# A change to a kernel

A Trainium2 kernel in raw Bass. Each change is traced through the code before it is run; then its result is given, and at the end why.

## The inputs

From the reference program:

~~~python
kernel_name = 'mk_conv_attn_hybrid_d4_conv_nchw512_r4_017889'
~~~

The reference program's inputs, by name, type and shape:

~~~text
x: float32 [8, 128, 16, 16]
L0_conv_Wq: float32 [16, 128]
L0_conv_bq: float32 [16]
L0_conv_Wk: float32 [16, 128]
L0_conv_bk: float32 [16]
L0_conv_Wv: float32 [128, 128]
L0_conv_bv: float32 [128]
L0_conv_gamma: float32 [1]
L0_conv_Wf: float32 [128, 128]
L0_conv_bn_w: float32 [128]
L0_conv_bn_b: float32 [128]
L0_conv_bn_mean: float32 [128]
L0_conv_bn_var: float32 [128]
L1_conv_Wq: float32 [64, 128]
L1_conv_bq: float32 [64]
L1_conv_Wk: float32 [64, 128]
L1_conv_bk: float32 [64]
L1_conv_Wv: float32 [128, 128]
L1_conv_bv: float32 [128]
L1_conv_Ws: float32 [16, 128]
L1_conv_bs: float32 [16]
L1_conv_We: float32 [16, 128]
L1_conv_be: float32 [16]
L2_attn_Wq: float32 [128, 128]
L2_attn_bq: float32 [128]
L2_attn_Wk: float32 [128, 128]
L2_attn_bk: float32 [128]
L2_attn_Wv: float32 [128, 128]
L2_attn_bv: float32 [128]
L2_attn_Wo: float32 [128, 128]
L2_attn_bo: float32 [128]
L2_ffn_gate_w: float32 [128, 8]
L2_ffn_gate_b: float32 [8]
L2_ffn_w1: float32 [8, 128, 512]
L2_ffn_b1: float32 [8, 512]
L2_ffn_w2: float32 [8, 512, 128]
L2_ffn_b2: float32 [8, 128]
L3_attn_Wq: float32 [128, 128]
L3_attn_Wkv: float32 [128, 256]
L3_attn_Wo: float32 [128, 128]
L3_attn_bo: float32 [128]
L3_ffn_router_w: float32 [128, 8]
L3_ffn_w1: float32 [8, 128, 256]
L3_ffn_w2: float32 [8, 256, 128]
L3_ffn_w3: float32 [8, 128, 256]
~~~

## The kernel

This version passes the check below. Parts that the changes do not touch are left out, as marked.

~~~python
from contextlib import ExitStack
import numpy as np
import concourse.bass as bass
from concourse import mybir
F32 = mybir.dt.float32
F32R = mybir.dt.float32r
BF16 = mybir.dt.bfloat16
ALU = mybir.AluOpType
ACT = mybir.ActivationFunctionType
AX = mybir.AxisListType
P = 128
B = 8
N = 256
S = N // P
T = B * N
H, DH = 8, 16
KD = 16
QK1 = 64
E = 8
TOPK = 2
F2 = 512
F3 = 256
CH = 512
NCH = T // CH
BLK = B * P
FREE_W = 2
FREE_ACC = 2
FREE_H = 3
FREE_Y = NCH + 1
BN_EPS = 1e-5
LN_EPS = 1e-5
PACK = [
# ... lines 33 to 40 left out
AT = {}
# ... lines 42 to 45 left out
NPACK = _at
class Chain:
    def __init__(self, engine, sem):
        self.engine, self.sem, self.base, self.n, self.total = engine, sem, None, 0, 0
    def done(self, ins):
        ins.then_inc(self.sem, 1)
        self.n += 1
        return ins
    def wait(self):
        if self.base is None:
            self.engine.wait_ge(self.sem, self.total + self.n)
        else:
            self.engine.wait_ge(self.sem, self.base + self.n)
    def loop(self, i, per):
        self.total += self.n
        self.base, self.n, self.per = i * per + self.total, 0, per
# ... lines 62 to 65 left out
def build(nc, a, out):
    ctx = ExitStack()
    with ctx:
        def sb(name, shape, dt=F32):
            return ctx.enter_context(nc.sbuf_tensor(name, shape, dt))
        def sem(name):
            return ctx.enter_context(nc.semaphore(name))
        ps = ctx.enter_context(nc.psum_tensor("ps", [P, 8, CH], F32))
        def psb(bank):
            return ps[:, bank, :].bitcast(BF16)
        w = sb("w", [P, NPACK])
        def wc(name, lo=0, hi=None, rows=P):
            x, y = AT[name]
            return w[0:rows, x + lo:(y if hi is None else x + hi)]
# ... lines 80 to 88 left out
        lnT = sb("lnT", [P, S, BLK])
        xH = sb("xH", [P, T], F32R)
        xL = sb("xL", [P, T], F32R)
        acc = sb("acc", [P, T])
        gd = nc.dram_tensor("gates_scratch", [2, E, T], F32, kind="Internal").ap()
        wb2 = sb("wb2", [P, B, 2 * P])
        bb2 = sb("bb2", [P, B, 3 * P])
        room = ExitStack()
        def own(name, shape, dt=F32):
            return room.enter_context(nc.sbuf_tensor(name, shape, dt))
# ... lines 99 to 127 left out
        chv, chp = Chain(None, dve_s), Chain(None, pool_s)
# ... lines 129 to 137 left out
        def _(sp):
            early = AT["bias1"][1]
            sp.dma_start(w[:, 0:early], a["pack"][:, 0:early]).then_inc(s_w, 16)
            def images_in(p, i):
                sp.dma_start(xs[:, p, :].rearrange("c (b n) -> c b n", b=2),
                             a["x"][bass.ds(2 * i, 2)].rearrange("b c n -> c b n")).then_inc(m[f"xs{p}"], 16)
            images_in(0, 0)
            images_in(1, 1)
            sp.dma_start(w[:, early:], a["pack"][:, early:]).then_inc(s_w2, 16)
            for p in range(2):
                sp.wait_ge(m["fp"], p + 1)
                images_in(p, 2 + p)
        @block.gpsimd
        def _(pool):
            chp.engine = pool
            chp.done(pool.memset(halfs[:], -0.5))
            pool.wait_ge(s_w, 16)
            chp.done(pool.tensor_scalar(bn_s[:], wc("bn_var"), BN_EPS, None, ALU.add))
            chp.wait()
            chp.done(pool.tensor_tensor(bn_inv[:], bn_s[:], halfs[:, 0:1], ALU.pow))
            chp.wait()
            pool.tensor_tensor(bn_s[:], wc("bn_w"), bn_inv[:], ALU.mult).then_inc(s_set_p, 1)
            pool.wait_ge(s_w2, 16)
            for dst, plain, swapped in ((wb2, "Wqkv2", "Wqk2r"), (bb2, "bqkv2", "bqk2r")):
                for i, (c_, s_) in enumerate((("cosq", "sinq"), ("cosk", "sink"))):
                    def heads(name):
                        return wc(name, i * P, (i + 1) * P).rearrange("p (h d) -> p h d", h=H)[:, None].to_broadcast([P, B, H, DH])
                    def angle(name):
                        return wc(name).rearrange("p (b d) -> p b d", b=B)[:, :, None].to_broadcast([P, B, H, DH])
                    o = dst[:, :, i * P:(i + 1) * P].rearrange("p b (h d) -> p b h d", h=H)
                    turned = rtmp[:].rearrange("p b (h d) -> p b h d", h=H)
                    chp.done(pool.tensor_tensor(o, heads(plain), angle(c_), ALU.mult))
                    chp.done(pool.tensor_tensor(turned, heads(swapped), angle(s_), ALU.mult))
                    chp.wait()
                    chp.done(pool.tensor_tensor(o, o, turned, ALU.add))
                    chp.wait()
            chp.done(pool.tensor_copy(bb2[:, :, 2 * P:], wc("bqkv2", 2 * P, 3 * P)[:, None].to_broadcast([P, B, P])))
            chp.wait()
            pool.memset(acc[:], 0.0).then_inc(s_rot, 1)
# ... lines 177 to 246 left out
        def _(act):
            act.wait_ge(s_set_v, 3)
            act.preload_act_table(ACT.Exp)
            def values(p, i):
                act.wait_ge(m["vtp"], i + 1)
                act.activation(vT0[:, p], bank(p, 2).rearrange("p (a b) -> p a b", a=4), ACT.Copy).then_inc(m["vt0"], 1)
            def exponentials(p, i):
                act.wait_ge(m["nm"], i + 1)
                for c in range(4):
                    act.activation(A0[:, p, c, :], bank(p, c // 2)[:, (c % 2) * N:(c % 2 + 1) * N], ACT.Exp,
                                   bias=nm0[:, p, c:c + 1], accum_out=sm0[:, p, c:c + 1]).then_inc(m["ex"], 1)
            def copy(p, i):
                act.wait_ge(m["atp"], 2 * i + 1)
                act.activation(AT0[:, p, 0:2, :], bank(p, 2).rearrange("p (a b) -> p a b", a=2), ACT.Copy).then_inc(m["at0a"], 1)
            def norm_relu(p, i):
                act.wait_ge(m["fp"], i + 1)
                act.activation(x1[:, p, :], bank(p, 0), ACT.Relu, bias=bn_t[:], scale=bn_s[:]).then_inc(m["x1"], 1)
            def keys1(p, i):
                act.wait_ge(m["kep"], i + 1)
                act.activation(ke1[:, p, :], bank(p, 0)[0:KD], ACT.Identity, bias=wc("be1", rows=KD)).then_inc(m["ke"], 1)
            def gate_exp(p, i):
                act.wait_ge(m["z"], i + 1)
                act.activation(g1[:, p, :], g1[:, p, :], ACT.Exp, scale=-1.0 / QK1).then_inc(m["ez"], 1)
            def exponentials1(p, i):
                act.wait_ge(m["nm1"], i + 1)
                for b in range(2):
                    act.activation(a1[:, p, b, :], bank(p, 1)[:, b * KD:(b + 1) * KD], ACT.Exp, bias=nm1[:, p, b:b + 1],
                                   accum_out=sm1[:, p, b:b + 1]).then_inc(m["ex1"], 1)
            with act.Fori(0, 2) as j:
                in_step((values, exponentials, copy, norm_relu, gate_exp, keys1, exponentials1), j)
# ... lines 277 to 295 left out
            def normalise(p, i):
                dve.wait_ge(m["ex"], 4 * i + 4)
                chv.done(dve.reciprocal(sm0[:, p, :], sm0[:, p, :]))
                chv.wait()
                dve.tensor_tensor(A0[:, p], A0[:, p], sm0[:, p, :, None].to_broadcast([P, 4, N]), ALU.mult).then_inc(m["an"], 1)
# ... lines 301 to 357 left out
        def ln_variance(dve, ch, s):
            ch.wait()
            dve.tensor_scalar(var[:, s, :], mv[:, s, :, 1], LN_EPS, None, ALU.add).then_inc(ln["var"], 1)
        def ln_pool(pool, n, s):
            pool.wait_ge(ln["var"], S * n + s + 1)
            pool.tensor_tensor(rstd[:, s, :], var[:, s, :], halfs[:], ALU.pow).then_inc(ln["rst"], 1)
        def ln_apply(dve, n, s):
            dve.wait_ge(ln["rst"], S * n + s + 1)
            for b in range(B):
                k = dve.tensor_scalar(xc[:, s, b, :], t[:, s, b, :], mv[:, s, b, 0:1], rstd[:, s, b:b + 1], ALU.subtract, ALU.mult)
            k.then_inc(ln["nrm"], 1)
        def add_bias(pool, n, name, done):
            for s in range(S):
                pool.wait_ge(ln["nrm"], S * n + s + 1)
                ts = t[:, s]
                pool.tensor_tensor(ts, ts, wc(name)[:, None].to_broadcast([P, B, P]), ALU.add).then_inc(done, 1)
        def flat(banks):
            return banks.rearrange("p a b -> p (a b)")
# ... lines 376 to 387 left out
        POOLS, PES = (1, 3, 4, 6, 7), (0, 2, 5)
# ... lines 389 to 398 left out
        def _(pool):
            for s in range(S):
                ln_pool(pool, 0, s)
            used = []
            for s in range(S):
                for which, (product, ready, count) in enumerate(((multiplied, "qkv", 2), (weighted, "pn", 1))):
                    pool.wait_ge(m2[ready], count * (s + 1))
                    for q in POOLS:
                        if len(used) >= 2:
                            pool.wait_ge(m2["red"], red_after(*used[-2]))
                        product(pool, s, q, prp[:, len(used) % 2]).then_inc(m2["pp"], 1)
                        used.append((s, which, q))
                    if s == 0 and which == 0:
                        add_bias(pool, 0, "bo2", m2["tbo"])
            ln_pool(pool, 1, 0)
        @block2.scalar
        def _(act):
            act.preload_act_table(ACT.Exp)
            ln_copies(act, 0, m2["ltp"], m2["lt"])
            for s in range(S):
                act.wait_ge(m2["ep"], s + 1)
                act.activation(sc2[:, s], sc2[:, s], ACT.Exp).then_inc(m2["e"], 1)
                act.wait_ge(m2["otp"], s + 1)
                act.activation(oT2[:, s, :], flat(ps[:, OTB2[s]:OTB2[s] + 2, :]), ACT.Copy).then_inc(m2["ot"], 1)
        @block2.tensor
        def _(pe):
            for s in range(S):
                ln_transposes(pe, 0, m2["ltp"], s)
            pe.wait_ge(s_rot, 1)
            for s in range(S):
                for g in range(2):
                    if s == 0:
                        pe.wait_ge(m2["lt"], 2 if g else 1)
                    else:
                        pe.wait_ge(m2["qkv"], g + 1)
                    for b in range(4):
                        i = 4 * g + b
                        lhsT, o = lnT[:, s, i * P:(i + 1) * P], ps[:, 4 * (1 - g) + b, :]
                        pe.matmul(o[:, 0:2 * P], lhsT, wb2[:, i, :], start=True, stop=True)
                        x = pe.matmul(o[:, 2 * P:3 * P], lhsT, wc("Wqkv2", 2 * P, 3 * P), start=True, stop=True)
                    x.then_inc(m2["qp"], 1)
            pe.wait_ge(m2["qkv"], 4)
            for s in range(S):
                for i, q in enumerate(PES):
                    pe.wait_ge(m2["pd"], len(PES) * s + i + 1)
                    o = ps[:, OTB2[s] + q // 4, (q % 4) * P:(q % 4 + 1) * P]
                    for k in range(B):
                        x = pe.matmul(o, prd[:, i % 2, k, :], ident, start=k == 0, stop=k == B - 1)
                    x.then_inc(m2["pred"], 1)
                pe.wait_ge(m2["red"], red_after(s, 1, B - 1))
                for q in range(B):
                    if q not in PES:
                        x = pe.transpose(ps[:, OTB2[s] + q // 4, (q % 4) * P:(q % 4 + 1) * P], o2[:, s, q, :], ident)
                x.then_inc(m2["otp"], 1)
                pe.wait_ge(m2["ot"], s + 1)
                for b in range(B):
                    x = pe.matmul(ps[:, FB2[s] + b // 4, (b % 4) * P:(b % 4 + 1) * P], oT2[:, s, b * P:(b + 1) * P], wc("Wo2"),
                                  start=True, stop=True)
                x.then_inc(m2["op"], 1)
        @block2.vector
        def _(dve):
# ... lines 460 to 492 left out
            def centre(s):
                dve.wait_ge(m2["red"], red_after(s, 0, B - 1))
                sc = sc2[:, s]
                chv.done(dve.tensor_reduce(mx2[:, s], sc.rearrange("p q k h -> p q h k"), AX.X, ALU.max))
                chv.wait()
                dve.tensor_tensor(sc, sc, mx2[:, s][:, :, None].to_broadcast([P, B, B, H]), ALU.subtract).then_inc(m2["ep"], 1)
            def normalise(s):
                dve.wait_ge(m2["e"], s + 1)
                chv.done(dve.tensor_reduce(mx2[:, s], sc2[:, s].rearrange("p q k h -> p q h k"), AX.X, ALU.add))
                chv.wait()
                chv.done(dve.reciprocal(mx2[:, s], mx2[:, s]))
                chv.wait()
                dve.tensor_tensor(sc2[:, s], sc2[:, s], mx2[:, s][:, :, None].to_broadcast([P, B, B, H]), ALU.mult).then_inc(m2["pn"], 1)
                dve.wait_ge(m2["pn"], s + 1)
            def add(s):
                dve.wait_ge(m2["op"], s + 1)
                dve.wait_ge(m2["tbo"], s + 1)
                ts = t[:, s]
                dve.tensor_tensor(ts, ts, ps[:, FB2[s]:FB2[s] + 2, :].rearrange("p a (b c) -> p (a b) c", c=P), ALU.add).then_inc(m2["done"], 1)
# ... lines 512 to 533 left out
            ln_apply(dve, 1, 0)
            add(1)
        gs = {n: sem("gate_" + n) for n in "ltp lt xl lgp ep e g gp gT st".split()}
        def gate_feature_major(xT, s):
            return xT[:].rearrange("p (b s n) -> p b s n", b=B, s=S)[:, :, s, :]
        def experts(layer, w_in, n_up, hid, gate_w, gate_b):
            hc = hid // P
# ... lines 541 to 543 left out
            R = S * B
# ... lines 545 to 553 left out
            G = own(f"G_{layer}", [P, 2, T])
# ... lines 555 to 558 left out
            def rounds(engine):
                for k in range(2 * NCH):
                    yield 0, k, False
                with engine.Fori(1, E // 2 - 1) as j:
                    for k in range(2 * NCH):
                        yield j, k, False
                for k in range(2 * NCH):
                    yield E // 2 - 1, k, True
# ... lines 567 to 572 left out
            def _(sp):
                def weights(j, p):
                    sp.wait_ge(z["split"], 2 * j + p + 1)
                    sp.dma_start(wraw[:, p, :], w_in[bass.ds(2 * j + p, 1)].rearrange("e p n -> p (e n)")).then_inc(zw[p][0], 16)
                def gates(j, p):
                    e = 2 * j + p
                    sp.wait_ge(z["yg"], NCH * e + 1)
                    for a_half in range(2):
                        c = slice(a_half * T // 2, (a_half + 1) * T // 2)
                        sp.dma_start(G[:, p, c], gd[layer][bass.ds(e, 1), c].to_broadcast([P, T // 2])).then_inc(zw[p][1 + a_half], 16)
                weights(0, 0)
                weights(0, 1)
                for s in range(S):
                    sp.wait_ge(gs["gT"], S * layer + s + 1)
                    sp.dma_start(gd[layer].rearrange("e (b s n) -> e b s n", b=B, s=S)[:, :, s, :],
                                 gT[:, s, :].rearrange("e (b n) -> e b n", b=B)).then_inc(gs["st"], 16)
                sp.wait_ge(gs["st"], 16 * S * (layer + 1))
                gates(0, 0)
                gates(0, 1)
                with sp.Fori(1, E // 2) as j:
                    for p in range(2):
                        weights(j, p)
                        gates(j, p)
                if layer == 1:
                    for c in range(NCH):
                        sp.wait_ge(z["acc"], (E - 1) * NCH + c + 1 + FREE_ACC)
                        sp.dma_start(out.rearrange("b c n -> c b n")[:, 2 * c:2 * c + 2, :],
                                     acc[:, c * CH:(c + 1) * CH].rearrange("c (b n) -> c b n", b=2)).then_inc(fin["st"], 16)
                    sp.wait_ge(fin["st"], 16 * NCH)
            @blk.gpsimd
            def _(pool):
                pool.sem_inc(z["split"], FREE_W)
                chp.engine = pool
                chp.done(pool.memset(cmp[:], 0.0))
                for s in range(S):
                    if layer == 1 or s == 1:
                        ln_pool(pool, nn, s)
                pool.sem_inc(z["acc"], FREE_ACC)
                def lower(j, p):
                    pool.wait_ge(z["wH"], 2 * j + p + 1)
                    pool.tensor_tensor(wL[:, p, 0:wcols], wraw[:, p, 0:wcols], wH[:, p, 0:wcols].bitcast(F32), ALU.subtract).then_inc(z["split"], 1)
                lower(0, 0)
                if layer == 1:
                    pool.wait_ge(fin["done"], NCH)
                for j, k, last in rounds(pool):
                    if k == 1:
                        lower(j, 1)
                    if k == NCH + 1 and not last:
                        lower(j + 1, 0)
                    c = k % NCH
                    pool.wait_ge(z["yg"], 2 * NCH * j + k + 1 + FREE_Y)
                    pool.tensor_tensor(acc[:, c * CH:(c + 1) * CH], acc[:, c * CH:(c + 1) * CH], yg[:, k % 2, :], ALU.add).then_inc(z["acc"], 1)
            @blk.scalar
            def _(act):
                act.preload_act_table(ACT.Exp)
                if layer == 1:
                    for c in range(NCH):
                        act.wait_ge(fin["tp"], c + 1)
                        act.activation(acc[:, c * CH:(c + 1) * CH], ps[:, 4 + c, :], ACT.Copy).then_inc(fin["done"], 1)
                for s in range(S):
                    act.wait_ge(gs["ltp"], S * layer + s + 1)
                    act.activation(lnT[:, s, :], flat(ps[:, 2 * s:2 * s + 2, :]), ACT.Copy).then_inc(gs["lt"], 1)
                act.wait_ge(gs["ep"], layer + 1)
                act.activation(pg[:], lg[:], ACT.Exp).then_inc(gs["e"], 1)
                act.preload_act_table(ACT.Gelu if layer == 0 else ACT.Silu)
                for j, k, last in rounds(act):
                    item = 2 * NCH * j + k
                    act.wait_ge(z["hl"], 2 * (item - 1) + FREE_H)
                    for h in range(hc):
                        act.wait_ge(z["hp"], item * hc + h + 1)
                        if layer == 0:
                            act.activation(hraw[:, k % 2, h, :], ps[:, h, :], ACT.Gelu,
                                           bias=bias[:, k // NCH, h:h + 1]).then_inc(z["act"], 1)
                        else:
                            act.activation(hraw[:, k % 2, h, :], ps[:, 2 * h, :], ACT.Silu).then_inc(z["act"], 1)
                    if layer == 1:
                        act.wait_ge(z["yp"], item - 1 + FREE_Y)
                        for h in range(hc):
                            act.wait_ge(z["hm"], item * hc + h + 1)
                            act.activation(hH[:, k % 2, h, :], hraw[:, k % 2, h, :], ACT.Copy).then_inc(z["hH"], 1)
                    if isinstance(j, int) and item == 0:
                        for s in range(S):
                            act.wait_ge(gs["gp"], S * layer + s + 1)
                            act.activation(gT[:, s, :].rearrange("p (a b) -> p a b", a=2), ps[0:E, 4 + 2 * s:6 + 2 * s, :], ACT.Copy).then_inc(gs["gT"], 1)
            @blk.tensor
            def _(pe):
                if layer == 1:
                    for c in range(NCH):
                        for i in range(4):
                            x = pe.transpose(ps[:, 4 + c, i * P:(i + 1) * P], t[:, i % 2, 2 * c + i // 2, :], ident)
                        x.then_inc(fin["tp"], 1)
                LGB = 6
                for s in range(S):
# ... lines 666 to 730 left out
            def _(dve):
                chv.engine = dve
                half = hc // 2
                def upper(j, p):
                    dve.wait_ge(zw[p][0], 16 * (j + 1))
                    if not isinstance(j, int) or j > 0:
                        dve.wait_ge(z["yp"], NCH * (2 * j + p - 1) + FREE_Y)
                    if layer == 0:
                        dve.tensor_copy(bias[:, p, :], wraw[:, p, wcols:])
                    dve.tensor_copy(wH[:, p, 0:wcols], wraw[:, p, 0:wcols]).then_inc(z["wH"], 1)
# ... lines 741 to 754 left out
                    dve.tensor_tensor(gate_feature_major(xL, s), lnv, gate_feature_major(xH, s).bitcast(F32), ALU.subtract).then_inc(gs["xl"], 1)
# ... lines 756 to 797 left out
                    dve.tensor_tensor(tc, tc, ps[:, 6 + c % 2, :].rearrange("p (b s c) -> p b s c", b=2, s=2), ALU.add).then_inc(fin["done"], 1)
# ... lines 799 to 818 left out
                for j, k, last in rounds(dve):
                    item = 2 * NCH * j + k
                    if layer == 1:
                        for h in range(hc):
                            dve.wait_ge(z["act"], item * hc + h + 1)
                            dve.tensor_tensor(hraw[:, k % 2, h, :], hraw[:, k % 2, h, :], ps[:, 2 * h + 1, :], ALU.mult).then_inc(z["hm"], 1)
                    if layer == 1:
                        gated_before(j, k)
                    for g in range(2):
# ... lines 828 to 833 left out
                        dve.wait_ge(z["hH"], 2 * item + g + 1)
                        dve.tensor_tensor(hL[:, k % 2, g * half:(g + 1) * half, :], src, hi.bitcast(F32), ALU.subtract).then_inc(z["hl"], 1)
                    if layer == 0:
                        gated_before(j, k)
# ... lines 838 to 850 left out
                        ln_variance(dve, chv, s)
        experts(0, a["ex2"], 1, F2, "gate2", "gateb2")
        room.close()
        wq3H, wq3L = own("wq3H", [P, 2 * P], F32R), own("wq3L", [P, 2 * P], F32R)
        wk3H, wk3L = own("wk3H", [P, 2 * P], F32R), own("wk3L", [P, 2 * P], F32R)
        wv3H, wv3L = own("wv3H", [P, P], F32R), own("wv3L", [P, P], F32R)
        wo3 = own("wo3", [P, 3, P], BF16)
        wtmp = own("wtmp", [P, P])
        q3H, q3L = own("q3H", [P, 2, N], F32R), own("q3L", [P, 2, N], F32R)
        k3H, k3S = own("k3H", [P, 2, N], F32R), own("k3S", [P, 2, N], F32R)
        v3r = own("v3r", [P, 2, S, P])
        vp3 = own("vp3", [P, B, S, H, 3, DH], BF16)
        mx3 = own("mx3", [P, H // 2, 2 * S])
        sm3 = own("sm3", [P, H // 2, 2 * S])
        smb3 = own("smb3", [P, H // 2, 2 * S], BF16)
        s3 = own("s3", [P, 2, 2 * S, N], BF16)
        p3 = own("p3", [P, 2, 2 * S, N], BF16)
        pT3 = own("pT3", [P, 2, 2, S, N], BF16)
        o3b = own("o3b", [P, S, P], BF16)
        oT3 = own("oT3", [P, N], BF16)
        m3 = {n: sem("at3_" + n) for n in
              "wh wl wr wo ltp lt xl vp vb vr v2 v prj pru prl sp sb sub ex p tp pt op o otp ot fp done tbo".split()}
        block4 = room.enter_context(nc.Block())
        QKB, TB, SB, OB = 0, 1, 2, 6
        def images(engine, step, around=None):
            for g in range(4):
                step(0, g, True)
            with engine.Fori(1, B - 2) as b:
                if around:
                    around(b)
                for g in range(4):
                    step(b, g, False)
            if around:
                around(None)
            for b in (B - 2, B - 1):
                for g in range(4):
                    step(b, g, False)
        def there(b, g):
            return not isinstance(b, int) or b < B
        def fragment(b, g, n):
            return b + (g + n) // 4, (g + n) % 4 // 2, (g + n) % 2
        def ahead(b, g, n):
            return (b, g + n) if g + n < 4 else (b + 1, g + n - 4)
        def by_head(x):
            return x.rearrange("p s (h d) -> p s h d", h=H)
        @block4.gpsimd
        def _(pool):
            for s in range(S):
                ln_pool(pool, 2, s)
            for i, (name, wh, wl) in enumerate((("Wq3", wq3H, wq3L), ("Wk3", wk3H, wk3L), ("Wv3", wv3H, wv3L))):
                pool.wait_ge(m3["wh"], i + 1)
                pool.tensor_tensor(wl[:], wc(name), wh[:].bitcast(F32), ALU.subtract).then_inc(m3["wl"], 1)
            pool.wait_ge(m3["wh"], 4)
            pool.tensor_tensor(wtmp[:], wc("Wo3"), wo3[:, 0], ALU.subtract).then_inc(m3["wr"], 1)
            pool.wait_ge(m3["wr"], 1)
            pool.wait_ge(m3["wh"], 5)
            pool.tensor_tensor(wo3[:, 2], wtmp[:], wo3[:, 1], ALU.subtract).then_inc(m3["wo"], 1)
            add_bias(pool, 2, "bo3", m3["tbo"])
            for b in range(B):
                pool.wait_ge(m3["v2"], b + 1)
                pool.tensor_tensor(vp3[:, b, :, :, 2, :], by_head(v3r[:, b % 2]), vp3[:, b, :, :, 1, :], ALU.subtract).then_inc(m3["v"], 1)
        @block4.scalar
        def _(act):
            act.preload_act_table(ACT.Exp)
            for name, wh in (("Wq3", wq3H[:]), ("Wk3", wk3H[:]), ("Wv3", wv3H[:]), ("Wo3", wo3[:, 0])):
                act.activation(wh, wc(name), ACT.Copy).then_inc(m3["wh"], 1)
            ln_copies(act, 2, m3["ltp"], m3["lt"])
            act.wait_ge(m3["wr"], 1)
            act.activation(wo3[:, 1], wtmp[:], ACT.Copy).then_inc(m3["wh"], 1)
            def upper(b, g, part, bank=QKB):
                act.wait_ge(m3["prj"], 4 * b + 2 * g + part + 1)
                dst, scale = ((q3H, DH ** -0.5), (k3H, 1.0))[part]
                act.activation(dst[:, g, :], ps[:, bank, part * N:(part + 1) * N], ACT.Copy, scale=scale).then_inc(m3["pru"], 1)
            def rounded(b, g):
                i = 4 * b + g
                act.wait_ge(m3["sp"], i + 1)
                if not (isinstance(b, int) and i < 2):
                    act.wait_ge(m3["ex"], 4 * (i - 1))
                act.activation(s3[:, g % 2], ps[:, SB + 2 * (g % 2):SB + 2 * (g % 2) + 2, :].rearrange("p a (s n) -> p (a s) n", s=2), ACT.Copy).then_inc(m3["sb"], 1)
            def exponentials(b, g):
                i = 4 * b + g
                act.wait_ge(m3["sub"], 4 * i + 4)
                if not (isinstance(b, int) and i < 2):
                    act.wait_ge(m3["tp"], i - 1)
                for r in range(4):
                    act.activation(p3[:, g % 2, r, :], s3[:, g % 2, r, :], ACT.Exp, accum_out=sm3[:, g, r:r + 1]).then_inc(m3["ex"], 1)
            def evacuate(b, g):
                i = 4 * b + g
                act.wait_ge(m3["tp"], i + 1)
                if not (isinstance(b, int) and i < 2):
                    act.wait_ge(m3["op"], i - 1)
                act.activation(pT3[:, g % 2].rearrange("p h k n -> p (h k n)"), psb(TB), ACT.Copy).then_inc(m3["pt"], 1)
            for n in range(4):
                upper(*fragment(0, 0, n), bank=n)
            for b in range(B):
                act.wait_ge(m3["vp"], b + 1)
                act.activation(vp3[:, b, :, :, 0, :], by_head(ps[:, 4 + b % 4, 0:N].rearrange("p (s c) -> p s c", s=S)),
                               ACT.Copy).then_inc(m3["vb"], 1)
            rounded(0, 0)
            rounded(0, 1)
            upper(*fragment(0, 0, 4))
            exponentials(0, 0)
            def step(b, g, first):
                if there(*ahead(b, g, 2)):
                    rounded(*ahead(b, g, 2))
                if not (first and g == 0):
                    evacuate(*((b, g - 1) if g else (b - 1, 3)))
                if there(*fragment(b, g, 5)[:2]):
                    upper(*fragment(b, g, 5))
                if there(*ahead(b, g, 1)):
                    exponentials(*ahead(b, g, 1))
            images(act, step)
            evacuate(B - 1, 3)
        @block4.tensor
        def _(pe):
            for s in range(S):
                ln_transposes(pe, 2, m3["ltp"], s)
            pe.wait_ge(m3["wl"], 3)
            pe.wait_ge(m3["wo"], 1)
            pe.wait_ge(m3["xl"], S)
            def project(b, g, part, bank=QKB):
                n = 4 * b + 2 * g + part
                if not (isinstance(b, int) and n < 4):
                    pe.wait_ge(m3["prl"], n)
                xa, xb = xH[:, bass.ds(b * N, N)], xL[:, bass.ds(b * N, N)]
                wh, wl = ((wq3H, wq3L), (wk3H, wk3L))[part]
                o, c = ps[:, bank, part * N:(part + 1) * N], slice(g * P, (g + 1) * P)
                pe.matmul(o, wh[:, c], xa, start=True, stop=False)
                pe.matmul(o, wh[:, c], xb, start=False, stop=False)
                pe.matmul(o, wl[:, c], xa, start=False, stop=True).then_inc(m3["prj"], 1)
            def scores(b, g):
                i = 4 * b + g
                if g % 2 == 0:
                    pe.wait_ge(m3["prl"], 4 * b + g + 2)
                if not (isinstance(b, int) and i < 2):
                    pe.wait_ge(m3["sb"], i - 1)
                for h in (2 * g, 2 * g + 1):
                    r, q = 32 * (h % 4), h // 4
                    for s in range(S):
                        o = ps[:, SB + 2 * (g % 2) + h % 2, s * N:(s + 1) * N]
                        pe.matmul(o, q3H[r:r + 32, q, s * P:(s + 1) * P], k3S[r:r + 32, q, :], start=True, stop=False)
                        x = pe.matmul(o, q3L[r:r + 32, q, s * P:(s + 1) * P], k3S[r:r + 32, q, :], start=False, stop=True)
                x.then_inc(m3["sp"], 1)
            def transposed(b, g):
                i = 4 * b + g
                pe.wait_ge(m3["p"], 4 * i + 4)
                if not (isinstance(b, int) and i == 0):
                    pe.wait_ge(m3["pt"], i)
                if g in (1, 2) and not (isinstance(b, int) and b == 0):
                    pe.wait_ge(m3["ot" if g == 1 else "done"], b)
                for h in range(2):
                    for kt in range(S):
                        for s in range(S):
                            x = pe.transpose(psb(TB)[:, ((h * S + kt) * S + s) * P:((h * S + kt) * S + s + 1) * P],
                                             p3[:, g % 2, h * S + s, kt * P:(kt + 1) * P], identb[:])
                x.then_inc(m3["tp"], 1)
            def values(b, g):
                i = 4 * b + g
                pe.wait_ge(m3["pt"], i + 1)
                if g == 0 and not (isinstance(b, int) and b == 0):
                    pe.wait_ge(m3["o"], b)
                for h in (2 * g, 2 * g + 1):
# ... lines 1013 to 1018 left out
            def out_transposed(b):
                pe.wait_ge(m3["o"], b + 1)
                for s in range(S):
                    x = pe.transpose(psb(TB)[:, s * P:(s + 1) * P], o3b[:, s, :], identb[:])
                x.then_inc(m3["otp"], 1)
            def final(b):
                pe.wait_ge(m3["ot"], b + 1)
                for s in range(S):
                    for i in range(3):
                        x = pe.matmul(ps[:, TB, s * P:(s + 1) * P], oT3[:, s * P:(s + 1) * P], wo3[:, i, :], start=i == 0, stop=i == 2)
                x.then_inc(m3["fp"], 1)
            for n in range(4):
                project(*fragment(0, 0, n), bank=n)
            for b in range(B):
                if b >= 4:
                    pe.wait_ge(m3["vr"], b - 3)
                for s in range(S):
                    o, c = ps[:, 4 + b % 4, s * P:(s + 1) * P], slice(b * N + s * P, b * N + (s + 1) * P)
                    pe.matmul(o, xH[:, c], wv3H[:], start=True, stop=False)
                    pe.matmul(o, xL[:, c], wv3H[:], start=False, stop=False)
                    x = pe.matmul(o, xH[:, c], wv3L[:], start=False, stop=True)
                x.then_inc(m3["vp"], 1)
            pe.wait_ge(m3["prl"], 4)
            scores(0, 0)
            pe.wait_ge(m3["vr"], B)
            scores(0, 1)
            project(*fragment(0, 0, 4))
            scores(0, 2)
            project(*fragment(0, 0, 5))
            pe.wait_ge(m3["v"], B)
            def step(b, g, first):
                if there(*ahead(b, g, 3)):
                    scores(*ahead(b, g, 3))
                if not (first and g == 0):
                    values(*((b, g - 1) if g else (b - 1, 3)))
                if g == 1 and not first:
                    out_transposed(b - 1)
                if g == 2 and not first:
                    final(b - 1)
                transposed(b, g)
                if there(*fragment(b, g, 6)[:2]):
                    project(*fragment(b, g, 6))
# ... lines 1061 to 1065 left out
        def _(dve):
            chv.engine = dve
            for s in range(S):
                ln_apply(dve, 2, s)
            for s in range(S):
                dve.wait_ge(m3["lt"], s + 1)
                lnv = lnT[:, s, :].rearrange("p (b n) -> p b n", b=B)
                chv.done(dve.tensor_copy(gate_feature_major(xH, s), lnv))
                chv.wait()
                dve.tensor_tensor(gate_feature_major(xL, s), lnv, gate_feature_major(xH, s).bitcast(F32), ALU.subtract).then_inc(m3["xl"], 1)
            def lower(b, g, part, bank=QKB):
                dve.wait_ge(m3["pru"], 4 * b + 2 * g + part + 1)
                src = ps[:, bank, part * N:(part + 1) * N]
                if part == 0:
                    x = dve.scalar_tensor_tensor(q3L[:, g, :], src, DH ** -0.5, q3H[:, g, :].bitcast(F32), ALU.mult, ALU.subtract)
                else:
                    x = dve.scalar_tensor_tensor(k3S[:, g, :], k3H[:, g, :].bitcast(F32), wc("kmask"), src, ALU.mult, ALU.add)
                x.then_inc(m3["prl"], 1)
            def centre(b, g):
                dve.wait_ge(m3["sb"], 4 * b + g + 1)
                chv.done(dve.tensor_reduce(mx3[:, g, :], s3[:, g % 2], AX.X, ALU.max))
                chv.wait()
                for r in range(4):
                    dve.tensor_scalar(s3[:, g % 2, r, :], s3[:, g % 2, r, :], mx3[:, g, r:r + 1], None, ALU.subtract).then_inc(m3["sub"], 1)
            def normalise(b, g):
                dve.wait_ge(m3["ex"], 4 * (4 * b + g) + 4)
                chv.done(dve.tensor_copy(smb3[:, g, :], sm3[:, g, :]))
                chv.wait()
                chv.done(dve.reciprocal(sm3[:, g, :], smb3[:, g, :]))
                chv.wait()
                for r in range(4):
                    dve.tensor_scalar(p3[:, g % 2, r, :], p3[:, g % 2, r, :], sm3[:, g, r:r + 1], None, ALU.mult).then_inc(m3["p"], 1)
            def gather(b):
                dve.wait_ge(m3["op"], 4 * b + 4)
                if not isinstance(b, int) or b > 0:
                    dve.wait_ge(m3["otp"], b)
                with nc.allow_low_precision(reason="the reference's output here is bfloat16; the sum itself is float32"):
                    dve.tensor_reduce(by_head(o3b[:]), ps[:, OB:OB + 2, 0:384].rearrange("p s (h a d) -> p s h d a", h=H, a=3),
                                      AX.X, ALU.add).then_inc(m3["o"], 1)
            def copy_out(b):
                dve.wait_ge(m3["otp"], b + 1)
                if not isinstance(b, int) or b > 0:
                    dve.wait_ge(m3["fp"], b)
                dve.tensor_copy(oT3[:], psb(TB)[:, 0:N]).then_inc(m3["ot"], 1)
            def add(b):
                dve.wait_ge(m3["fp"], b + 1)
                tb = t[:, :, bass.ds(b, 1), :].rearrange("p s b c -> p s (b c)")
                dve.tensor_tensor(tb, tb, ps[:, TB, 0:N].rearrange("p (s c) -> p s c", s=S), ALU.add).then_inc(m3["done"], 1)
            def split_values(b):
                dve.wait_ge(m3["vb"], b + 1)
                if b >= 2:
                    dve.wait_ge(m3["v"], b - 1)
                dve.tensor_tensor(by_head(v3r[:, b % 2]), by_head(ps[:, 4 + b % 4, 0:N].rearrange("p (s c) -> p s c", s=S)),
                                  vp3[:, b, :, :, 0, :], ALU.subtract).then_inc(m3["vr"], 1)
                dve.wait_ge(m3["vr"], b + 1)
                dve.tensor_copy(vp3[:, b, :, :, 1, :], by_head(v3r[:, b % 2])).then_inc(m3["v2"], 1)
            for n in range(4):
                lower(*fragment(0, 0, n), bank=n)
            for b in range(B):
                split_values(b)
            centre(0, 0)
            lower(*fragment(0, 0, 4))
            def step(b, g, first):
                if there(*ahead(b, g, 1)):
                    centre(*ahead(b, g, 1))
                normalise(b, g)
                if there(*fragment(b, g, 5)[:2]):
                    lower(*fragment(b, g, 5))
                if g == 0 and not first:
                    gather(b - 1)
                if g == 1 and not first:
                    copy_out(b - 1)
                if g == 2 and not first:
                    add(b - 1)
            def count(b):
                if b is None:
                    chv.end(B - 3)
                else:
                    chv.loop(b - 1, 12)
            dve.wait_ge(m3["tbo"], S)
            images(dve, step, count)
            gather(B - 1)
            copy_out(B - 1)
            add(B - 1)
        experts(1, a["ex3"], 2, F3, "router3", None)
        room.close()
def _layout(inp):
    def rows(v):
        return np.tile(np.asarray(v).reshape(1, -1), (P, 1))
# ... lines 1155 to 1160 left out
    def slots(x):
        return np.repeat(x.reshape(P, H, 1, DH), 2, axis=2).reshape(P, 2 * H * DH)
# ... lines 1163 to 1191 left out
def kernel(**inputs):
# ... lines 1193 to 1196 left out
    args = {k: nc.dram_tensor(f"in_{k}", v.shape, mybir.dt.from_np(v.dtype), kind="ExternalInput").ap() for k, v in arrays.items()}
    out = nc.dram_tensor("out", (B, P, N), F32, kind="ExternalOutput").ap()
# ... lines 1199 to 1202 left out
~~~

## The check

Each version is built for the chip and then run in the instruction-level simulator with its race detector on. The run must end, and the outputs must be finite and agree with the reference within bounds. A version can fail by a data race, a semaphore race, a deadlock, NaN or inf, wrong values, a read of memory that it has not written, or a refusal by the build. The simulator fills memory that was never written with NaN and refuses most reads of bytes that still belong to an earlier tile.

## Change 1, to the kernel above

~~~diff
--- before.py
+++ after.py
@@ -91,6 +91,11 @@
         xL = sb("xL", [P, T], F32R)
         acc = sb("acc", [P, T])
         gd = nc.dram_tensor("gates_scratch", [2, E, T], F32, kind="Internal").ap()
+        wq3H, wq3L = sb("wq3H", [P, 2 * P], F32R), sb("wq3L", [P, 2 * P], F32R)
+        wk3H, wk3L = sb("wk3H", [P, 2 * P], F32R), sb("wk3L", [P, 2 * P], F32R)
+        wv3H, wv3L = sb("wv3H", [P, P], F32R), sb("wv3L", [P, P], F32R)
+        wo3 = sb("wo3", [P, 3, P], BF16)
+        wtmp = sb("wtmp", [P, P])
         wb2 = sb("wb2", [P, B, 2 * P])
         bb2 = sb("bb2", [P, B, 3 * P])
         room = ExitStack()
@@ -534,6 +539,7 @@
             ln_apply(dve, 1, 0)
             add(1)
         gs = {n: sem("gate_" + n) for n in "ltp lt xl lgp ep e g gp gT st".split()}
+        w3 = {n: sem("w3_" + n) for n in "h l r o".split()}
         def gate_feature_major(xT, s):
             return xT[:].rearrange("p (b s n) -> p b s n", b=B, s=S)[:, :, s, :]
         def experts(layer, w_in, n_up, hid, gate_w, gate_b):
@@ -612,6 +618,15 @@
                     pool.wait_ge(z["wH"], 2 * j + p + 1)
                     pool.tensor_tensor(wL[:, p, 0:wcols], wraw[:, p, 0:wcols], wH[:, p, 0:wcols].bitcast(F32), ALU.subtract).then_inc(z["split"], 1)
                 lower(0, 0)
+                if layer == 0:
+                    for i, (name, wh, wl) in enumerate((("Wq3", wq3H, wq3L), ("Wk3", wk3H, wk3L), ("Wv3", wv3H, wv3L))):
+                        pool.wait_ge(w3["h"], i + 1)
+                        pool.tensor_tensor(wl[:], wc(name), wh[:].bitcast(F32), ALU.subtract).then_inc(w3["l"], 1)
+                    pool.wait_ge(w3["h"], 4)
+                    pool.tensor_tensor(wtmp[:], wc("Wo3"), wo3[:, 0], ALU.subtract).then_inc(w3["r"], 1)
+                    pool.wait_ge(w3["r"], 1)
+                    pool.wait_ge(w3["h"], 5)
+                    pool.tensor_tensor(wo3[:, 2], wtmp[:], wo3[:, 1], ALU.subtract).then_inc(w3["o"], 1)
                 if layer == 1:
                     pool.wait_ge(fin["done"], NCH)
                 for j, k, last in rounds(pool):
@@ -625,6 +640,9 @@
             @blk.scalar
             def _(act):
                 act.preload_act_table(ACT.Exp)
+                if layer == 0:
+                    for name, wh in (("Wq3", wq3H[:]), ("Wk3", wk3H[:]), ("Wv3", wv3H[:]), ("Wo3", wo3[:, 0])):
+                        act.activation(wh, wc(name), ACT.Copy).then_inc(w3["h"], 1)
                 if layer == 1:
                     for c in range(NCH):
                         act.wait_ge(fin["tp"], c + 1)
@@ -634,6 +652,9 @@
                     act.activation(lnT[:, s, :], flat(ps[:, 2 * s:2 * s + 2, :]), ACT.Copy).then_inc(gs["lt"], 1)
                 act.wait_ge(gs["ep"], layer + 1)
                 act.activation(pg[:], lg[:], ACT.Exp).then_inc(gs["e"], 1)
+                if layer == 0:
+                    act.wait_ge(w3["r"], 1)
+                    act.activation(wo3[:, 1], wtmp[:], ACT.Copy).then_inc(w3["h"], 1)
                 act.preload_act_table(ACT.Gelu if layer == 0 else ACT.Silu)
                 for j, k, last in rounds(act):
                     item = 2 * NCH * j + k
@@ -851,13 +872,9 @@
                         ln_variance(dve, chv, s)
         experts(0, a["ex2"], 1, F2, "gate2", "gateb2")
         room.close()
-        wq3H, wq3L = own("wq3H", [P, 2 * P], F32R), own("wq3L", [P, 2 * P], F32R)
-        wk3H, wk3L = own("wk3H", [P, 2 * P], F32R), own("wk3L", [P, 2 * P], F32R)
-        wv3H, wv3L = own("wv3H", [P, P], F32R), own("wv3L", [P, P], F32R)
-        wo3 = own("wo3", [P, 3, P], BF16)
-        wtmp = own("wtmp", [P, P])
         q3H, q3L = own("q3H", [P, 2, N], F32R), own("q3L", [P, 2, N], F32R)
         k3H, k3S = own("k3H", [P, 2, N], F32R), own("k3S", [P, 2, N], F32R)
+        v3f = own("v3f", [P, B, S, P])
         v3r = own("v3r", [P, 2, S, P])
         vp3 = own("vp3", [P, B, S, H, 3, DH], BF16)
         mx3 = own("mx3", [P, H // 2, 2 * S])
@@ -869,7 +886,7 @@
         o3b = own("o3b", [P, S, P], BF16)
         oT3 = own("oT3", [P, N], BF16)
         m3 = {n: sem("at3_" + n) for n in
-              "wh wl wr wo ltp lt xl vp vb vr v2 v prj pru prl sp sb sub ex p tp pt op o otp ot fp done tbo".split()}
+              "ltp xh xl vp vf v0 vr v prj pru prl sp sb sub ex sbr rc p tp pt op o otp ot fp done tbo".split()}
         block4 = room.enter_context(nc.Block())
         QKB, TB, SB, OB = 0, 1, 2, 6
         def images(engine, step, around=None):
@@ -897,26 +914,38 @@
         def _(pool):
             for s in range(S):
                 ln_pool(pool, 2, s)
-            for i, (name, wh, wl) in enumerate((("Wq3", wq3H, wq3L), ("Wk3", wk3H, wk3L), ("Wv3", wv3H, wv3L))):
-                pool.wait_ge(m3["wh"], i + 1)
-                pool.tensor_tensor(wl[:], wc(name), wh[:].bitcast(F32), ALU.subtract).then_inc(m3["wl"], 1)
-            pool.wait_ge(m3["wh"], 4)
-            pool.tensor_tensor(wtmp[:], wc("Wo3"), wo3[:, 0], ALU.subtract).then_inc(m3["wr"], 1)
-            pool.wait_ge(m3["wr"], 1)
-            pool.wait_ge(m3["wh"], 5)
-            pool.tensor_tensor(wo3[:, 2], wtmp[:], wo3[:, 1], ALU.subtract).then_inc(m3["wo"], 1)
-            add_bias(pool, 2, "bo3", m3["tbo"])
-            for b in range(B):
-                pool.wait_ge(m3["v2"], b + 1)
-                pool.tensor_tensor(vp3[:, b, :, :, 2, :], by_head(v3r[:, b % 2]), vp3[:, b, :, :, 1, :], ALU.subtract).then_inc(m3["v"], 1)
+            def split_values(b):
+                if b >= 2:
+                    pool.wait_ge(m3["v"], b - 1)
+                if b % 4 == 0:
+                    pool.wait_ge(m3["vf"], b // 4 + 1)
+                v, r = by_head(v3f[:, b]), by_head(v3r[:, b % 2])
+                pool.tensor_copy(vp3[:, b, :, :, 0, :], v).then_inc(m3["v0"], 1)
+                pool.wait_ge(m3["v0"], 2 * b + 1)
+                pool.tensor_tensor(r, v, vp3[:, b, :, :, 0, :], ALU.subtract).then_inc(m3["vr"], 1)
+                pool.wait_ge(m3["vr"], b + 1)
+                pool.tensor_copy(vp3[:, b, :, :, 1, :], r).then_inc(m3["v0"], 1)
+                pool.wait_ge(m3["v0"], 2 * b + 2)
+                pool.tensor_tensor(vp3[:, b, :, :, 2, :], r, vp3[:, b, :, :, 1, :], ALU.subtract).then_inc(m3["v"], 1)
+            def normalise(i):
+                g = i % 4
+                pool.wait_ge(m3["rc"], i + 1)
+                for r in range(4):
+                    pool.tensor_scalar(p3[:, g % 2, r, :], p3[:, g % 2, r, :], sm3[:, g, r:r + 1], None, ALU.mult).then_inc(m3["p"], 1)
+            split_values(0)
+            for i in range(4 * B):
+                normalise(i)
+                if i == 0:
+                    add_bias(pool, 2, "bo3", m3["tbo"])
+                if i % 4 == 1 and i // 4 + 1 < B:
+                    split_values(i // 4 + 1)
         @block4.scalar
         def _(act):
             act.preload_act_table(ACT.Exp)
-            for name, wh in (("Wq3", wq3H[:]), ("Wk3", wk3H[:]), ("Wv3", wv3H[:]), ("Wo3", wo3[:, 0])):
-                act.activation(wh, wc(name), ACT.Copy).then_inc(m3["wh"], 1)
-            ln_copies(act, 2, m3["ltp"], m3["lt"])
-            act.wait_ge(m3["wr"], 1)
-            act.activation(wo3[:, 1], wtmp[:], ACT.Copy).then_inc(m3["wh"], 1)
+            for s in range(S):
+                act.wait_ge(m3["ltp"], s + 1)
+                act.activation(gate_feature_major(xH, s), flat(ps[:, 2 * s:2 * s + 2, :]).rearrange("p (b n) -> p b n", b=B),
+                               ACT.Copy).then_inc(m3["xh"], 1)
             def upper(b, g, part, bank=QKB):
                 act.wait_ge(m3["prj"], 4 * b + 2 * g + part + 1)
                 dst, scale = ((q3H, DH ** -0.5), (k3H, 1.0))[part]
@@ -942,10 +971,9 @@
                 act.activation(pT3[:, g % 2].rearrange("p h k n -> p (h k n)"), psb(TB), ACT.Copy).then_inc(m3["pt"], 1)
             for n in range(4):
                 upper(*fragment(0, 0, n), bank=n)
-            for b in range(B):
-                act.wait_ge(m3["vp"], b + 1)
-                act.activation(vp3[:, b, :, :, 0, :], by_head(ps[:, 4 + b % 4, 0:N].rearrange("p (s c) -> p s c", s=S)),
-                               ACT.Copy).then_inc(m3["vb"], 1)
+            for q in range(2):
+                act.wait_ge(m3["vp"], 4 * q + 4)
+                act.activation(v3f[:, 4 * q:4 * q + 4].rearrange("p b s c -> p b (s c)"), ps[:, 4:8, 0:N], ACT.Copy).then_inc(m3["vf"], 1)
             rounded(0, 0)
             rounded(0, 1)
             upper(*fragment(0, 0, 4))
@@ -953,7 +981,7 @@
             def step(b, g, first):
                 if there(*ahead(b, g, 2)):
                     rounded(*ahead(b, g, 2))
-                if not (first and g == 0):
+                if g % 2 == 0 and not (first and g == 0):
                     evacuate(*((b, g - 1) if g else (b - 1, 3)))
                 if there(*fragment(b, g, 5)[:2]):
                     upper(*fragment(b, g, 5))
@@ -965,8 +993,8 @@
         def _(pe):
             for s in range(S):
                 ln_transposes(pe, 2, m3["ltp"], s)
-            pe.wait_ge(m3["wl"], 3)
-            pe.wait_ge(m3["wo"], 1)
+            pe.wait_ge(w3["l"], 3)
+            pe.wait_ge(w3["o"], 1)
             pe.wait_ge(m3["xl"], S)
             def project(b, g, part, bank=QKB):
                 n = 4 * b + 2 * g + part
@@ -1006,6 +1034,8 @@
                 x.then_inc(m3["tp"], 1)
             def values(b, g):
                 i = 4 * b + g
+                if g == 0 and (not isinstance(b, int) or b + 1 <= B):
+                    pe.wait_ge(m3["v"], b + 1)
                 pe.wait_ge(m3["pt"], i + 1)
                 if g == 0 and not (isinstance(b, int) and b == 0):
                     pe.wait_ge(m3["o"], b)
@@ -1030,8 +1060,8 @@
             for n in range(4):
                 project(*fragment(0, 0, n), bank=n)
             for b in range(B):
-                if b >= 4:
-                    pe.wait_ge(m3["vr"], b - 3)
+                if b == 4:
+                    pe.wait_ge(m3["vf"], 1)
                 for s in range(S):
                     o, c = ps[:, 4 + b % 4, s * P:(s + 1) * P], slice(b * N + s * P, b * N + (s + 1) * P)
                     pe.matmul(o, xH[:, c], wv3H[:], start=True, stop=False)
@@ -1040,12 +1070,11 @@
                 x.then_inc(m3["vp"], 1)
             pe.wait_ge(m3["prl"], 4)
             scores(0, 0)
-            pe.wait_ge(m3["vr"], B)
+            pe.wait_ge(m3["vf"], 2)
             scores(0, 1)
             project(*fragment(0, 0, 4))
             scores(0, 2)
             project(*fragment(0, 0, 5))
-            pe.wait_ge(m3["v"], B)
             def step(b, g, first):
                 if there(*ahead(b, g, 3)):
                     scores(*ahead(b, g, 3))
@@ -1068,11 +1097,9 @@
             for s in range(S):
                 ln_apply(dve, 2, s)
             for s in range(S):
-                dve.wait_ge(m3["lt"], s + 1)
-                lnv = lnT[:, s, :].rearrange("p (b n) -> p b n", b=B)
-                chv.done(dve.tensor_copy(gate_feature_major(xH, s), lnv))
-                chv.wait()
-                dve.tensor_tensor(gate_feature_major(xL, s), lnv, gate_feature_major(xH, s).bitcast(F32), ALU.subtract).then_inc(m3["xl"], 1)
+                dve.wait_ge(m3["xh"], s + 1)
+                dve.tensor_tensor(gate_feature_major(xL, s), flat(ps[:, 2 * s:2 * s + 2, :]).rearrange("p (b n) -> p b n", b=B),
+                                  gate_feature_major(xH, s).bitcast(F32), ALU.subtract).then_inc(m3["xl"], 1)
             def lower(b, g, part, bank=QKB):
                 dve.wait_ge(m3["pru"], 4 * b + 2 * g + part + 1)
                 src = ps[:, bank, part * N:(part + 1) * N]
@@ -1087,14 +1114,18 @@
                 chv.wait()
                 for r in range(4):
                     dve.tensor_scalar(s3[:, g % 2, r, :], s3[:, g % 2, r, :], mx3[:, g, r:r + 1], None, ALU.subtract).then_inc(m3["sub"], 1)
-            def normalise(b, g):
-                dve.wait_ge(m3["ex"], 4 * (4 * b + g) + 4)
-                chv.done(dve.tensor_copy(smb3[:, g, :], sm3[:, g, :]))
-                chv.wait()
-                chv.done(dve.reciprocal(sm3[:, g, :], smb3[:, g, :]))
-                chv.wait()
-                for r in range(4):
-                    dve.tensor_scalar(p3[:, g % 2, r, :], p3[:, g % 2, r, :], sm3[:, g, r:r + 1], None, ALU.mult).then_inc(m3["p"], 1)
+            def inverse(b, g):
+                i = 4 * b + g
+                dve.wait_ge(m3["ex"], 4 * i + 4)
+                dve.tensor_copy(smb3[:, g, :], sm3[:, g, :]).then_inc(m3["sbr"], 1)
+                dve.wait_ge(m3["sbr"], i + 1)
+                dve.reciprocal(sm3[:, g, :], smb3[:, g, :]).then_inc(m3["rc"], 1)
+            def evacuate(b, g):
+                i = 4 * b + g
+                dve.wait_ge(m3["tp"], i + 1)
+                if not (isinstance(b, int) and i < 2):
+                    dve.wait_ge(m3["op"], i - 1)
+                dve.tensor_copy(pT3[:, g % 2].rearrange("p h k n -> p (h k n)"), psb(TB)).then_inc(m3["pt"], 1)
             def gather(b):
                 dve.wait_ge(m3["op"], 4 * b + 4)
                 if not isinstance(b, int) or b > 0:
@@ -1108,27 +1139,20 @@
                     dve.wait_ge(m3["fp"], b)
                 dve.tensor_copy(oT3[:], psb(TB)[:, 0:N]).then_inc(m3["ot"], 1)
             def add(b):
+                dve.wait_ge(m3["tbo"], S)
                 dve.wait_ge(m3["fp"], b + 1)
                 tb = t[:, :, bass.ds(b, 1), :].rearrange("p s b c -> p s (b c)")
                 dve.tensor_tensor(tb, tb, ps[:, TB, 0:N].rearrange("p (s c) -> p s c", s=S), ALU.add).then_inc(m3["done"], 1)
-            def split_values(b):
-                dve.wait_ge(m3["vb"], b + 1)
-                if b >= 2:
-                    dve.wait_ge(m3["v"], b - 1)
-                dve.tensor_tensor(by_head(v3r[:, b % 2]), by_head(ps[:, 4 + b % 4, 0:N].rearrange("p (s c) -> p s c", s=S)),
-                                  vp3[:, b, :, :, 0, :], ALU.subtract).then_inc(m3["vr"], 1)
-                dve.wait_ge(m3["vr"], b + 1)
-                dve.tensor_copy(vp3[:, b, :, :, 1, :], by_head(v3r[:, b % 2])).then_inc(m3["v2"], 1)
             for n in range(4):
                 lower(*fragment(0, 0, n), bank=n)
-            for b in range(B):
-                split_values(b)
             centre(0, 0)
             lower(*fragment(0, 0, 4))
             def step(b, g, first):
                 if there(*ahead(b, g, 1)):
                     centre(*ahead(b, g, 1))
-                normalise(b, g)
+                inverse(b, g)
+                if g % 2:
+                    evacuate(b, g - 1)
                 if there(*fragment(b, g, 5)[:2]):
                     lower(*fragment(b, g, 5))
                 if g == 0 and not first:
@@ -1141,8 +1165,7 @@
                 if b is None:
                     chv.end(B - 3)
                 else:
-                    chv.loop(b - 1, 12)
-            dve.wait_ge(m3["tbo"], S)
+                    chv.loop(b - 1, 4)
             images(dve, step, count)
             gather(B - 1)
             copy_out(B - 1)
~~~

### Trace

1. Hunks in order.
 - Third-attention weights (wq3H/L, wk3H/L, wv3H/L, wo3, wtmp) move from `own` to `sb`.
 - Four semaphores w3 (h l r o) are added; the weight splits move to experts layer 0, on Pool and ScalarE.
 - v3f [128,8,2,128] is new. m3 loses wh wl wr wo lt vb v2 and gains xh vf v0 sbr rc.
 - block4 Pool now does the value splits and the softmax scaling. ScalarE writes xH from PSUM banks 0-3 and v3f from banks 4-7, and evacuates only odd fragments. VectorE computes inverses and evacuates even fragments.
 - PE waits change (w3 l/o, v, vf), `chv.loop` goes from 12 to 4, and the tbo wait moves into `add`.

2. Space. The moved weights cost 4x1024 + 2x512 + 768 + 512 = 6400 bytes per partition during the other phases. v3f adds 8192 in the last attention, where the moved weights were held already. Several allocations are left out, so the total cannot be formed; semaphores grow by a net two.

3. Weight split in layer 0: can Pool and ScalarE block each other? ScalarE issues four Copies (h=4) with no wait. Pool passes `lower(0, 0)`, makes three wl (l=3), waits h 4, writes wtmp (r=1), then waits h 5. ScalarE gives h 5 after gs["ep"], pg and r>=1. Pool is therefore held until the gates' exponent. Before the change its next wait was yg for round 0, which needs G, hence gT, hence the gates as well, so no earlier Pool work is displaced; `lower(0,1)` sits at k==1, after that yg. ScalarE's new wait follows its gs["e"] increment. No cycle appears in the printed lines, though part of the VectorE code here is left out.

4. Data of that split: wtmp is read by ScalarE after r, wo3[:,1] by Pool after h 5, and Pool's own wtmp after r 1. In block4 PE waits `w3["l"], 3` and `w3["o"], 1`; o follows h 5, so all three wo3 parts and every H part (read by the subtraction behind l) are covered.

5. xH/xL: ScalarE copies banks 2s,2s+1 after ltp s+1 and gives xh. VectorE subtracts from the same banks after xh s+1, so the two never touch one bank together: for s=1 ScalarE is on 2,3 while VectorE is on 0,1. PE projects into banks 0-3 only after xl>=2, which follows every read. The subtraction has one PSUM input. lnT is no longer read in this block. The body of `ln_transposes` is left out; the experts' lnT copies take the same banks.

6. Values: PE fills banks 4-7 for b=0..3 (vp 4). ScalarE copies [128,4,256] to v3f[0:4], vf 1. PE at b==4 waits vf 1, refills, vp 8, vf 2. scores(0,0) uses banks 2,3 behind prl 4; scores(0,1) uses banks 4,5 behind vf 2; OB 6,7 come later in PE order. The banks are safe.

7. Pool split for b=0: vf 1, copy v0=1, wait 1, subtract vr=1, wait, copy v0=2, wait 2, subtract v=1. For b=2: v>=1 frees v3r slot 0, then v0 waits are 5 and 6. For b=7: v>=6, vf 2, v0 15 and 16, v=8. Every step has a completion wait, which the Trainium skill's GPSIMD page requires between dependent Pool instructions across cores. All operands are SBUF, so Pool can access them.

8. Does PE get v in time? values(b,0) runs in step (b,1) and waits v b+1. split b runs after normalise(4(b-1)+1), which needs only rc of the preceding image. For b=7 the split follows normalise(25), before fragment 28. Closed.

9. Softmax scaling at fragment i: ex 4i+4, VectorE copies smb3, sbr i+1, reciprocal, rc i+1; Pool scales four rows, p 4i+4; PE transposes. Can ScalarE overwrite sm3 or p3 too early? exponentials(i) waits tp>=i-1, so transposed(i-2) is done, hence Pool's scaling i-2 also. p3 has two slots, sm3 four. smb3 at i+4 is written after ex of i+4, which follows tp>=i+3, p and rc through i+3, so the old reciprocal has finished. Reuse is ordered, even though no VectorE wait on rc exists.

10. Evacuation: VectorE at g=1,3 takes fragments 0,2; ScalarE at g=2,0 takes 1 and the previous 3, and the trailing call takes (7,3). All 32 are covered once. Slot 0 belongs to VectorE, slot 1 to ScalarE; op>=i-1 frees the slot. Can two engines' pt increments race? Increment i+2 needs tp i+2; transposed(i+1) first waits pt>=i+1. The increments are strictly chained, and bank 1 is never rewritten before its reader finishes.

11. Deadlock trial, image b:
 - PE step (b,0): scores(b,3) needs sb 4b+2; values(b-1,3) needs pt 4b from ScalarE step (b,0), whose rounded(b,2) needs scores already issued in step (b-1,3). transposed(b,0) then needs p from Pool's scaling, which waits for rc from VectorE's inverse(b,0). Project n=4b+6 waits prl 4b+6, given by lower in VectorE step (b,0).
 - Step (b,1): VectorE passes centre(b,2) on sb 4b+3, inverse(b,1), then evacuate(b,0) on tp 4b+1 and op 4b-1, both from earlier PE steps. PE's values(b,0) then has pt 4b+1. out_transposed has o b from VectorE step (b,0); copy_out follows, then transposed(b,1) sees ot b.
 - Step (b,2): ScalarE evacuates (b,1); PE runs values, final, and waits done b; VectorE's lower precedes add, so prl 4b+8 for scores(b+1,2) comes.
 - Step (b,3): evacuate(b,2) needs tp 4b+3 and op 4b+1, both earlier. No cycle.
 
 First image: i<2 skips the op guard and there is no add or copy_out. Last image: `there` drops the ahead work, and (7,2) and (7,3) are evacuated.

12. Bank 1 against the output path: out_transposed(b-1) follows values(b,0), hence pt 4b+1; final follows values(b,1), hence pt 4b+2; transposed(b,1) and (b,2) wait ot and done. Handing even fragments to VectorE leaves these fences intact.

13. Chain count: the loop body has four `centre` reduces, one done each; `normalise` had two each, so 12 becomes 4. `loop(b - 1, 4)` over b=1..5 and `end(B - 3)`=5 trips agree; `end` itself is left out. The removed xH copies lie before the loop and are absorbed in the total.

14. add waits tbo 2. Pool's add_bias follows normalise(0) and needs only nrm, which VectorE gives at its start. The first add, in step (1,2), finds it. The addition to t is ordered after Pool's.

15. Weighing: the riskiest new access is Pool's scaling of p3 with sm3, closed by `pool.wait_ge(m3["rc"], i + 1)` before it and by `act.wait_ge(m3["tp"], i - 1)` for reuse. What remains open is space and semaphore totals, plus unseen VectorE lines in layer 0. The forecast is that the version passes.

Verdict before the run: it passes the check (chance of passing: 80 in 100).

### Result

The version passed the check. It also gave the right result on a Trainium2 chip.

## Why change 1 passed

A near version failed with a data race:

~~~text
PsumBankConflict: PSUM bank conflict (core 0): Activation READ(ps) and the earlier DVE READ(ps) both use PSUM bank 1, partitions 0-31, and nothing orders them: the earlier instruction is DVE instruction #510 and engine Activation is only synchronized with DVE instructions through #501.
Prior Instruction I-4447 : DVE TensorCopy wait:S[at3_tp]>=1 out=[dt.bfloat16@pT3_set+512:[[2048, 128], [1, 512]]] in=[dt.bfloat16@ps_set+1536:[[8192, 128], [1, 512]]]  update:S[at3_ptv]++1
[cut]
~~~

From that version to this one (the hunks that bear on the fault; 3 others are left out):

~~~diff
--- before.py
+++ after.py
@@ -969,5 +969,5 @@
                 if not (isinstance(b, int) and i < 2):
                     act.wait_ge(m3["op"], i - 1)
-                act.activation(pT3[:, g % 2, 0].rearrange("p k n -> p (k n)"), psb(TB)[:, 0:CH], ACT.Copy).then_inc(m3["pta"], 1)
+                act.activation(pT3[:, g % 2].rearrange("p h k n -> p (h k n)"), psb(TB), ACT.Copy).then_inc(m3["pt"], 1)
             for n in range(4):
                 upper(*fragment(0, 0, n), bank=n)
@@ -982,5 +982,5 @@
                 if there(*ahead(b, g, 2)):
                     rounded(*ahead(b, g, 2))
-                if not (first and g == 0):
+                if g % 2 == 0 and not (first and g == 0):
                     evacuate(*((b, g - 1) if g else (b - 1, 3)))
                 if there(*fragment(b, g, 5)[:2]):
@@ -1024,6 +1024,5 @@
                 pe.wait_ge(m3["p"], 4 * i + 4)
                 if not (isinstance(b, int) and i == 0):
-                    pe.wait_ge(m3["pta"], i)
-                    pe.wait_ge(m3["ptv"], i)
+                    pe.wait_ge(m3["pt"], i)
                 if g in (1, 2) and not (isinstance(b, int) and b == 0):
                     pe.wait_ge(m3["ot" if g == 1 else "done"], b)
@@ -1128,5 +1126,5 @@
                 if not (isinstance(b, int) and i < 2):
                     dve.wait_ge(m3["op"], i - 1)
-                dve.tensor_copy(pT3[:, g % 2, 1].rearrange("p k n -> p (k n)"), psb(TB)[:, CH:2 * CH]).then_inc(m3["ptv"], 1)
+                dve.tensor_copy(pT3[:, g % 2].rearrange("p h k n -> p (h k n)"), psb(TB)).then_inc(m3["pt"], 1)
             def gather(b):
                 dve.wait_ge(m3["op"], 4 * b + 4)
@@ -1154,6 +1152,6 @@
                     centre(*ahead(b, g, 1))
                 inverse(b, g)
-                if not (first and g == 0):
-                    evacuate(*((b, g - 1) if g else (b - 1, 3)))
+                if g % 2:
+                    evacuate(b, g - 1)
                 if there(*fragment(b, g, 5)[:2]):
                     lower(*fragment(b, g, 5))
~~~

The easiest place to break is PSUM bank 1 (`TB`), now evacuated by two engines. One engine takes each fragment whole: VectorE runs `evacuate(b, g - 1)` under `if g % 2:`, so fragments 0 and 2. ScalarE runs it under `if g % 2 == 0 and not (first and g == 0)`, plus the trailing call, so fragments 1 and 3. Each copies all of `psb(TB)` and increments `pt`. Before PE transposes fragment i it passes `pe.wait_ge(m3["pt"], i)`, so `tp` reaches i+1 only after the earlier reader has finished. Two readers are never in bank 1 together.

The near version split each fragment: ScalarE read `psb(TB)[:, 0:CH]` and VectorE `psb(TB)[:, CH:2 * CH]`. Both waited for the same `tp` count and nothing ordered one after the other. The halves are disjoint, 512 bf16 each, but share one 2 KiB bank. The message names this pair: an Activation READ and the earlier DVE READ on bank 1, the DVE copy waiting `at3_tp` >= 1 at `ps_set+1536`, which is 1024 + 512. PE's waits on `pta` and `ptv` ordered PE after both readers, not the readers against each other.

The deciding rule is the PSUM skill page's and the message's: two engines in one bank and quadrant collide, reads against reads included.

The trace in hindsight. Step 10 decided it: parity covers all 32 fragments once, and `pt` chains the two engines.

Step 7, "For b=7: v>=6, vf 2": the `vf` wait stands under `b % 4 == 0`, so it is taken at b=0 and b=4, and not at 7.

Step 9, "p and rc through i+3": tp >= i+3 means transposes through fragment i+2, so p and rc through i+2; rc of fragment i is all that reuse needs, so the conclusion stands.

Step 15 calls the p3 scaling riskiest, while the near version broke at bank 1. The result settles the open space and semaphore totals and, for this run, the left-out layer 0 lines of step 3 and `end` of step 13.

To carry over. When PSUM evacuation is shared between ScalarE and VectorE, check by bank and quadrant, not by columns, that a semaphore orders the two readers; disjoint halves of one bank still collide.
